# A change to a kernel

A Trainium2 kernel in raw Bass. Each change is traced through the code before it is run; then its result is given, and at the end why.

## The inputs

The reference program's inputs, by name, type and shape:

~~~text
x: float32 [128, 64, 384]
adj: float32 [128, 64, 64]
L0_gnn_W_left: float32 [2, 384, 384]
L0_gnn_W_right: float32 [2, 384, 384]
L0_gnn_W_lin: float32 [2, 384, 384]
L0_gnn_b_lin: float32 [2, 384]
L0_gnn_ln_a: float32 [2, 384]
L0_gnn_ln_b: float32 [2, 384]
L1_gnn_Wl: float32 [2, 384, 384]
L1_gnn_bl: float32 [2, 384]
L1_gnn_Ws: float32 [2, 384, 384]
L1_gnn_bs: float32 [2, 384]
L1_gnn_Wr: float32 [2, 384, 384]
L1_gnn_br: float32 [2, 384]
L1_gnn_ln_w: float32 [2, 384]
L1_gnn_ln_b: float32 [2, 384]
~~~

## The kernel

This version passes the check below. Parts that the changes do not touch are left out, as marked.

~~~python
import numpy as np
import concourse.bass as bass
from concourse import mybir
from contextlib import ExitStack
F32 = mybir.dt.float32
F32R = mybir.dt.float32r
ALU = mybir.AluOpType
ACT = mybir.ActivationFunctionType
AX = mybir.AxisListType
GRAPHS, NODES, D = 128, 64, 384
LAYERS = 2
P = 128
KC = D // P
GT = 4
GROUPS = GRAPHS * NODES // (GT * P)
PAIR = 2
STEPS = GROUPS // PAIR
INST = LAYERS * PAIR
# ... lines 19 to 21 left out
TEMPER = 1.0 / float(np.sqrt(D))
CROSS = -float(2.0 ** 100)
# ... lines 24 to 26 left out
        self.jobs, self.body, self.last = len(body), body, last
        self.ahead = body.index(head[0]) if head else len(body)
# ... lines 29 to 31 left out
        skips = [body.index(name) for name in skips]
# ... lines 33 to 42 left out
        order = self.last if isinstance(step, int) and step == STEPS - 1 else self.body
        return (step + 1) * self.jobs + (order.index(name) + 1)
    def drained(self, name, step):
        return self.done(name, step) + CREDIT
# ... lines 47 to 51 left out
def as_f32(ap):
    return ap.bitcast(F32)
# ... lines 54 to 60 left out
class Core:
    def __init__(self, nc, ctx, next_weights):
        def sb(name, shape, dt=F32):
            return ctx.enter_context(nc.sbuf_tensor("core_" + name, shape, dt))
        def sem(name):
            return ctx.enter_context(nc.semaphore("core_" + name))
        self.ident = sb("ident", [P, P])
        self.W = [[[sb(f"w{l}{m}{s}", [P, KC, D], F32R) for s in range(2)] for m in range(3)] for l in range(LAYERS)]
        self.X = [sb(f"x{g}", [P, GT, D]) for g in range(PAIR)]
# ... lines 70 to 76 stand in the diff
        self.next_x_in, self.next_a_in = sem("next_x_in"), sem("next_a_in")
        self.stored = [sem(f"stored{g}") for g in range(PAIR)]
        self.all_stored = (STEPS + 1) * 16
def network0(nc, core, x, x_t, adj, adj_t, w_left, w_right, w_lin_t, b_lin, ln_a, ln_b, out):
    def plan():
# ... lines 82 to 98 stand in the diff
        def sb(name, shape, dt=F32):
            return ctx.enter_context(nc.sbuf_tensor("n0_" + name, shape, dt))
        def sem(name):
            return ctx.enter_context(nc.semaphore("n0_" + name))
        ident, W, X, O, A, bank, ubank = core.ident, core.W, core.X, core.O, core.A, core.bank, core.ubank
        bias, gain, beta = (sb(n, [P, LAYERS, D]) for n in ("bias", "gain", "beta"))
# ... lines 105 to 107 left out
        HT = [[sb(f"ht{g}{s}", [P, KC, GT * P], F32R) for s in range(2)] for g in range(PAIR)]
        N = [sb(f"n{s}", [P, KC, 2, GT * P], F32R) for s in range(2)]
        HB = sb("hb", [P, SLOTS, D])
        HL = [sb(f"hl{s}", [P, GT, HLW], F32R) for s in range(2)]
        UM = [sb(f"um{k}", [P, 2, 2, P]) for k in range(2)]
        E = sb("e", [P, GT, P])
        PR = [sb(f"p{s}", [P, GT, P], F32R) for s in range(2)]
        half, mhalf = sb("half", [P, GT]), sb("mhalf", [P, GT])
        ST, MV = sb("st", [P, GT, 6]), sb("mv", [P, GT, 2])
        WS, SD, FC = sb("ws", [P, GT]), sb("sd", [P, GT]), sb("fc", [P, GT])
        ST2, MV2, VE = sb("st2", [P, GT, 6]), sb("mv2", [P, GT, 2]), sb("ve", [P, GT])
        RS, NB = ([sb(f"{n}{g}", [P, GT]) for g in range(PAIR)] for n in ("rs", "nb"))
        scratch, scratch2 = sb("scratch", [P, 8]), sb("scratch2", [P, 4, GT])
        raw = [sb(f"raw{i}", [P, KC, D]) for i in range(4)]
        stage = [r[:, :, :] for r in raw] + [o[:, 0:KC, :] for o in O]
        bank_full = sem("bank_full")
        drained = sem("drained")
# ... lines 125 to 127 left out
        ht_hi, n_hi = sem("ht_hi"), sem("n_hi")
        u_full, u_masked, u_added = sem("u_full"), sem("u_masked"), sem("u_added")
        e_done, p_done, p_hi, p_lo = sem("e_done"), sem("p_done"), sem("p_hi"), sem("p_lo")
# ... lines 131 to 133 left out
        v_done = sem("v_done")
        w_in = [[sem(f"w_in{m}{k}") for k in range(KC)] for m in range(len(stage))]
        c_in, w_hi, w_lo, zeroed, made = (sem(n) for n in ("c_in", "w_hi", "w_lo", "zeroed", "made"))
# ... lines 137 to 139 left out
        ag = adj.rearrange("(g t q) j i -> g q j t i", q=2, t=GT)
        atg = adj_t.rearrange("(g t q) i j -> g q i t j", q=2, t=GT)
# ... lines 142 to 147 stand in the diff
            def weight(m, k):
                sp.dma_start(stage[m][:, k], mats[m][0][k * P:(k + 1) * P]).then_inc(w_in[m][k], 16)
            def next_weight(i):
                sp.dma_start(raw[i % len(raw)][:, :, :], core.next_mats[i][0].rearrange("(k p) h -> p k h", p=P)).then_inc(core.next_w_in[i], 16)
# ... lines 152 to 221 left out
        def _(pe):
            pe.wait_ge(made, MADE)
            pe.wait_ge(bank_full, jobs.ahead)
            def start(name, it):
                pe.wait_ge(drained, jobs.free(name, it))
                return bank[jobs.bank_of[name]]
            def head(it, l, g):
                pe.wait_ge(o_ready, it * PAIR + g + 1)
                for c in range(KC):
                    ps = start(("T", l, g, c), it)
                    for t in range(GT):
                        last = pe.transpose(ps[:, t * P:(t + 1) * P], O[g][:, t, c * P:(c + 1) * P], ident[:, :])
                    last.then_inc(bank_full, 1)
# ... lines 235 to 241 stand in the diff
                    if i == 0:
                        if l == 0:
                            pe.wait_ge(xt_lo, (it * PAIR + g) * KC + k + 1)
                        else:
                            pe.wait_ge(drained, jobs.drained(("T", l, g, k), it))
                    if c == 0:
                        weight_ready(l, g, side, k)
# ... lines 249 to 255 stand in the diff
                for k in range(2):
                    pe.wait_ge(u_masked, n * 2 + (k + 1))
                    for t in range(2):
                        cols = slice((2 * k + t) * P, (2 * k + t + 1) * P)
                        for c in range(KC):
                            for j, (a, b) in enumerate(TERMS):
# ... lines 262 to 268 stand in the diff
                for c in range(KC):
# ... lines 270 to 305 stand in the diff
                _, l, kind = mats[m]
                act.wait_ge(w_in[m][k], 16)
                act.activation(W[l][kind][0][:, k, :], stage[m][:, k], ACT.Copy).then_inc(w_hi, 1)
            def next_weight(i):
# ... lines 310 to 314 left out
            def split_x(it, g, c):
                if not (isinstance(it, int) and it == 0):
                    act.wait_ge(bank_full, jobs.done(("H", LAYERS - 1, g, GT - 1), it - 1))
                act.wait_ge(xt_in[c], (it * PAIR + g + 1) * 16)
                act.activation(HT[g][0][:, c, :], F[:, c, :], ACT.Copy).then_inc(ht_hi, 1)
            def split_t(it, l, g):
                for c in range(KC):
                    name = ("T", l, g, c)
                    act.wait_ge(bank_full, jobs.done(name, it))
                    act.activation(HT[g][0][:, c, :], bank[jobs.bank_of[name]][:, :], ACT.Relu).then_inc(ht_hi, 1)
            def split_n(it, l, g):
                for i in range(2 * KC):
                    name = ("N", l, g, i)
                    act.wait_ge(bank_full, jobs.done(name, it))
                    act.activation(N[0][:, i % KC, i // KC, :], bank[jobs.bank_of[name]][:, :], ACT.Copy).then_inc(n_hi, 1)
            def exps(it, l, g):
                n = it * INST + (l * PAIR + g)
                for k in range(2):
                    act.wait_ge(u_added, n * 2 + (k + 1 + 2))
                    act.activation(E[:, 2 * k:2 * k + 2, :], E[:, 2 * k:2 * k + 2, :], ACT.Exp, scale=TEMPER).then_inc(e_done, 1)
            def split_p(it, l, g):
                n = it * INST + (l * PAIR + g)
                for k in range(2):
                    act.wait_ge(p_done, n * 2 + (k + 1 + 2))
                    act.activation(PR[0][:, 2 * k:2 * k + 2, :], E[:, 2 * k:2 * k + 2, :], ACT.Copy).then_inc(p_hi, 1)
            def split_h(it, l, g, t):
                act.wait_ge(drained, jobs.drained(("H", l, g, t), it))
                act.activation(HL[0][:, t, 0:D], HB[:, t % SLOTS, :], ACT.Copy).then_inc(hl_hi, 1)
            def normalise(it, g):
                act.wait_ge(nb_ready, it * PAIR + (g + 1))
                for t in range(GT):
                    ins = act.activation(O[g][:, t, :], O[g][:, t, :], ACT.Identity, bias=NB[g][:, t:t + 1], scale=RS[g][:, t:t + 1])
                ins.then_inc(o_out, 1)
            def body(it, first=False, last=False):
                for k in range(INST):
                    l, g = divmod(k, PAIR)
# ... lines 351 to 367 stand in the diff
                            for c in range(KC):
                                split_weight(m, c)
                    if k == 0 and not first:
                        normalise(it - 1, 1)
# ... lines 372 to 378 stand in the diff
            for m in range(1, HEAD_MATS):
                for c in range(KC):
                    split_weight(m, c)
            body(0, first=True)
# ... lines 383 to 389 stand in the diff
        def _(pool):
            identity(pool, ident, zeroed, made)
# ... lines 392 to 430 left out
            def split_h(it, l, g, t):
                pool.wait_ge(hl_hi, (it * INST + (l * PAIR + g)) * GT + (t + 1))
                pool.tensor_tensor(HL[1][:, t, 0:D], HB[:, t % SLOTS, :], as_f32(HL[0][:, t, 0:D]), ALU.subtract).then_inc(hl_lo, 1)
            def deviation(it, l, g):
                pool.wait_ge(var_ready, it * INST + (l * PAIR + g + 1))
                pool.tensor_tensor(SD[:, :], MV[:, :, 1], half[:, :], ALU.pow).then_inc(sd_ready, 1)
# ... lines 437 to 439 left out
            def body(it, first=False, last=False):
# ... lines 441 to 481 stand in the diff
                _, l, kind = mats[m]
                dve.wait_ge(w_hi, m * KC + k + 1)
                dve.tensor_tensor(W[l][kind][1][:, k, :], stage[m][:, k], as_f32(W[l][kind][0][:, k, :]), ALU.subtract).then_inc(w_lo, 1)
            def next_weight(i):
                _, l, m = core.next_mats[i]
                dve.wait_ge(core.next_w_hi, i + 1)
                dve.tensor_tensor(W[l][m][1][:, :, :], raw[i % len(raw)][:, :, :],
                                  as_f32(W[l][m][0][:, :, :]), ALU.subtract).then_inc(core.next_w_lo, 1)
            def split_x(it, g, c):
                dve.wait_ge(ht_hi, (it * INST + g) * KC + (c + 1))
                dve.tensor_tensor(HT[g][1][:, c, :], F[:, c, :], as_f32(HT[g][0][:, c, :]), ALU.subtract).then_inc(xt_lo, 1)
            dve.memset(scratch[:, 0:1], 0.0).then_inc(drained, CREDIT + jobs.ahead)
# ... lines 494 to 500 stand in the diff
                count[0] += 1
                ins.then_inc(v_done, 1)
                return count[0]
            def own(it, k):
                dve.wait_ge(v_done, it * V_STEPS + k)
            def full(name, it):
                dve.wait_ge(bank_full, jobs.done(name, it))
                return bank[jobs.bank_of[name]]
            def split_t(it, l, g):
                for c in range(KC):
                    ps = full(("T", l, g, c), it)
# ... lines 512 to 522 stand in the diff
                if l == 0:
                    dve.wait_ge(a_free[g], it + 1)
                for k in range(2):
                    dve.wait_ge(u_full, n * 2 + (k + 1))
# ... lines 527 to 537 stand in the diff
                    pair = (t0, t0 + 1)
# ... lines 539 to 546 stand in the diff
                        ins = dve.bn_aggr(MV[:, t, :], ST[:, t, :])
                        if t == GT - 1:
                            ins.then_inc(var_ready, 1)
                        else:
                            a[t] = step(ins)
                    for t in pair:
# ... lines 553 to 566 stand in the diff
                    if l == LAYERS - 1:
                        s[t] = step(ins)
# ... lines 569 to 580 left out
            def final_statistics(now, it, g, s):
# ... lines 582 to 592 left out
                dve.tensor_scalar(VE[:, :], MV2[:, :, 1], 1e-5, None, ALU.add).then_inc(var2_ready, 1)
            def minus_mean(it, g):
# ... lines 595 to 645 stand in the diff
                split_weight(0, c)
# ... lines 647 to 650 left out
            body(0, first=True)
            with dve.Fori(1, STEPS - 1, 1) as it:
# ... lines 653 to 665 stand in the diff
        order = []
        for k in range(INST):
            l, g = divmod(k, PAIR)
            nl, ng = following(k)
# ... lines 670 to 676 left out
    HEAD = [("T", 0, 0, c) for c in range(KC)]
    jobs = Plan(plan(False), plan(True), HEAD, skips=[("C", l, 0, 0) for l in range(LAYERS)])
    BT = 2
    SLOTS = 4
    ctx = ExitStack()
    with ctx:
        def sb(name, shape, dt=F32):
# ... lines 684 to 692 stand in the diff
        HT = [sb(f"ht{g}", [P, 2, KC, GT * P], F32R) for g in range(PAIR)]
# ... lines 694 to 701 stand in the diff
        ES, DG = sb("es", [P, GT, P]), sb("dg", [P, GT])
# ... lines 703 to 705 left out
        ST, MV = sb("st", [P, GT, 6]), sb("mv", [P, GT, 2])
        SS, DEN, D2, VV, FC = (sb(n, [P, GT]) for n in ("ss", "den", "d2", "vv", "fc"))
        ST2, MV2, VE = sb("st2", [P, GT, 6]), sb("mv2", [P, GT, 2]), sb("ve", [P, GT])
        RS, NB = ([sb(f"{n}{g}", [P, GT]) for g in range(PAIR)] for n in ("rs", "nb"))
        scratch, scratch2 = sb("scratch", [P, 12]), sb("scratch2", [P, 4, GT])
        bank_full = sem("bank_full")
# ... lines 712 to 730 stand in the diff
        block = ctx.enter_context(nc.Block())
# ... lines 732 to 761 left out
        def _(pe):
            pe.wait_ge(bank_full, jobs.ahead)
            def start(name, it):
                pe.wait_ge(drained, jobs.free(name, it))
                return bank[jobs.bank_of[name]]
            def head(it, l, g):
# ... lines 768 to 772 left out
                for c in range(KC):
# ... lines 774 to 777 left out
                    last.then_inc(bank_full, 1 + jobs.behind if before_loop else 1)
# ... lines 779 to 810 stand in the diff
                    for c in range(KC):
# ... lines 812 to 826 left out
            def body(it, last=False):
                for k in range(INST):
                    l, g = divmod(k, PAIR)
# ... lines 830 to 836 stand in the diff
                    project(it, l, g, 3, (UPPER,))
# ... lines 838 to 843 left out
                    if on:
                        scores(*ahead)
# ... lines 846 to 852 stand in the diff
            with pe.Fori(0, STEPS - 1, 1) as it:
# ... lines 854 to 856 left out
        def _(act):
            act.activation(identr[:, :], ident[:, :], ACT.Copy).then_inc(identr_made, 1)
            def split_t(it, l, g):
                for c in range(KC):
                    name, step = ("T", l, g, c), it - (l == 0 and g == 0)
                    act.wait_ge(bank_full, jobs.done(name, step))
# ... lines 863 to 885 stand in the diff
                    act.activation(HL[0][:, m, t, 0:D], HB[:, (2 * t + m) % SLOTS, :], ACT.Copy).then_inc(hl_hi, 1)
            def split_p(it, l, g):
                pl, pg = divmod((l * PAIR + g - 1) % INST, PAIR)
                act.wait_ge(em_done, it * INST + (l * PAIR + g + 2))
                act.wait_ge(bank_full, jobs.done(("C", pl, pg, GT - 1), it - (l == 0 and g == 0)))
                act.activation(PR[0][:, :, :, :], EM[:, :, :, :], ACT.Copy).then_inc(p_hi, 1)
# ... lines 892 to 896 left out
            def body(it, first=False, last=False):
                for k in range(INST):
# ... lines 899 to 906 left out
                    if on:
                        split_t(*ahead)
# ... lines 909 to 915 stand in the diff
                    if k == INST - 1:
# ... lines 917 to 923 stand in the diff
                body(it)
            body(STEPS - 1, last=True)
# ... lines 926 to 932 stand in the diff
            pool.wait_ge(made, 1)
            pool.memset(as_f32(HL[1][:, :, :, D:HLW]), 0.0)
# ... lines 935 to 952 left out
            def diagonal(it, l, g):
                n = it * INST + (l * PAIR + g)
# ... lines 955 to 961 stand in the diff
                pool.tensor_tensor(PR[1][:, :, :, :].rearrange("p s t i -> p (s t i)"), EM[:, :, :, :].rearrange("p s t i -> p (s t i)"),
                                   as_f32(PR[0][:, :, :, :]).rearrange("p s t i -> p (s t i)"), ALU.subtract).then_inc(p_lo, 1)
            def deviation(it, l, g):
                pool.wait_ge(var_ready, it * INST + (l * PAIR + g + 1))
                pool.tensor_tensor(FC[:, :], VV[:, :], mhalf[:, :], ALU.pow).then_inc(sd_ready, 1)
# ... lines 967 to 992 left out
        V_RESIDUAL = 4 * GT - 1
        V_STEPS = INST * (3 * GT + 2) + PAIR * V_RESIDUAL
        @block.vector
        def _(dve):
            dve.memset(scratch[:, 0:1], 0.0).then_inc(drained, CREDIT + jobs.ahead)
            for g in range(PAIR):
                dve.memset(scratch[:, 2 + g:3 + g], 0.0).then_inc(stored[g], 16)
            dve.memset(scratch[:, 4:5], 0.0).then_inc(dg_done, 1)
# ... lines 1001 to 1010 stand in the diff
                ins.then_inc(v_done, 1)
                return count[0]
            def own(it, k):
                dve.wait_ge(v_done, it * V_STEPS + k)
            def full(name, it):
                dve.wait_ge(bank_full, jobs.done(name, it))
                return bank[jobs.bank_of[name]]
            def split_t(it, l, g):
                for c in range(KC):
# ... lines 1020 to 1025 left out
                    else:
                        dve.scalar_tensor_tensor(lo, ps[:, :], 0.0, hi, ALU.max, ALU.subtract).then_inc(drained, 1)
# ... lines 1028 to 1043 stand in the diff
                    ps = full(("R", l, g, (t, m)), it)
                    if m == SELF:
# ... lines 1046 to 1050 left out
            def mask_exp(it, l, g):
                n = it * INST + (l * PAIR + g)
# ... lines 1053 to 1061 stand in the diff
                dve.tensor_reduce(DG[:, :], ES[:, :, :], AX.X, ALU.add).then_inc(dg_done, 1)
            def statistics(it, l, g):
# ... lines 1064 to 1121 left out
            def minus_mean(it, g):
                dve.wait_ge(rs_ready, it * PAIR + (g + 1))
                dve.scalar_tensor_tensor(NB[g][:, :], MV2[:, :, 0], -1.0, RS[g][:, :], ALU.mult, ALU.mult).then_inc(nb_ready, 1)
            def body(it, first=False, last=False):
                count[0] = V_RESIDUAL if first else 0
                for k in range(INST):
# ... lines 1128 to 1147 left out
                    if ended:
                        minus_mean(before, 1 - g)
# ... lines 1150 to 1156 stand in the diff
                dve.wait_ge(core.stored[g], core.all_stored)
            body(0, first=True)
# ... lines 1159 to 1170 left out
        core = Core(nc, ctx, (a["L1_gnn_Wl"], a["L1_gnn_Wr"], a["L1_gnn_Ws"]))
# ... lines 1172 to 1195 left out
~~~

## The check

Each version is built for the chip and then run in the instruction-level simulator with its race detector on. The run must end, and the outputs must be finite and agree with the reference within bounds. A version can fail by a data race, a semaphore race, a deadlock, NaN or inf, wrong values, a read of memory that it has not written, or a refusal by the build. The simulator fills memory that was never written with NaN and refuses most reads of bytes that still belong to an earlier tile. The race detector takes semaphore waits and drains, with what follows from them, as order. Queue order serves between TensorE's matmuls and transposes, except in the row-tile case below; on another engine it does not order a compute instruction's write after an earlier compute instruction's read, whatever the distance. It also counts as data races, when nothing orders them, two engines on one PSUM bank and 32-partition quadrant, reads included; two matmuls from different row tiles of one tiling mode into one bank and quadrant; and two Pool instructions in which different Q7 cores both read or both write the same 16 partitions, the cores being counted from each operand's start partition. A wait on an engine's compute instruction covers its earlier compute instructions. Most reads of SBUF or PSUM bytes last written under another tensor's name are refused, padding included.

## Change 1, to the kernel above

~~~diff
--- before.py
+++ after.py
@@ -70,7 +70,8 @@
         self.O = [sb(f"o{g}", [P, GT, D]) for g in range(PAIR)]
         self.A = [sb(f"a{g}", [P, GT, P]) for g in range(PAIR)]
         self.bank = [ctx.enter_context(nc.psum_tensor(f"core_bank{i}", [P, 512], F32)) for i in range(RING)]
-        self.ubank = [ctx.enter_context(nc.psum_tensor(f"core_u{i}", [P, 512], F32)) for i in range(PAIR)]
+        self.upair = ctx.enter_context(nc.psum_tensor("core_u", [P, PAIR, 512], F32))
+        self.ubank = [self.upair[:, i] for i in range(PAIR)]
         self.next_mats = [(next_weights[m][l], l, m) for l in range(LAYERS) for m in range(3)]
         self.next_w_in = [sem(f"next_w_in{m}") for m in range(len(self.next_mats))]
         self.next_w_hi, self.next_w_lo = sem("next_w_hi"), sem("next_w_lo")
@@ -82,17 +83,18 @@
         order = []
         for k in range(INST):
             l, g = divmod(k, PAIR)
-            pl, pg = divmod(k - 1, PAIR)
+            pl, pg = divmod((k - 1) % INST, PAIR)
             nl, ng = following(k)
             order += [("N", l, g, i) for i in range(KC)]
-            order += [("C", pl, pg, t) for t in range(GT)] if k else []
+            order += [("C", pl, pg, t) for t in range(GT)]
             order += [("N", l, g, i) for i in range(KC, 2 * KC)]
             order += [("H", l, g, t) for t in range(GT - 1)]
             order += [("T", nl, ng, c) for c in range(KC)] if nl else []
             order += [("H", l, g, GT - 1)]
-        order += [("C", LAYERS - 1, PAIR - 1, t) for t in range(GT)]
         return order
-    jobs = Plan(plan(), plan(), [], skips=[("H", *divmod(k, PAIR), 0) for k in range(INST)])
+    jobs = Plan(plan(), plan(), [], skips=[("N", *divmod(k, PAIR), 0) for k in range(INST)])
+    def combined(it, l, g):
+        return it + (l * PAIR + g == INST - 1)
     SLOTS = 4
     ctx = ExitStack()
     with ctx:
@@ -142,6 +144,7 @@
         LEFT, RIGHT, LIN = range(3)
         mats = [(w[l], l, kind) for l in range(LAYERS) for kind, w in ((LEFT, w_left), (RIGHT, w_right), (LIN, w_lin_t))]
         HEAD_MATS = len(mats) // LAYERS
+        NEXT_MATS = (range(0, 2), range(2, 3), range(3, len(core.next_mats)))
         block = ctx.enter_context(nc.Block())
         @block.sync
         def _(sp):
@@ -235,7 +238,7 @@
             def weight_ready(l, g, kind, k=KC - 1):
                 if g == 0:
                     pe.wait_ge(w_lo, (l * HEAD_MATS + kind) * KC + k + 1)
-            def project_scores(it, l, g, i):
+            def project_scores(it, l, g, i, absent=0):
                 side, c = i // KC, i % KC
                 ps = start(("N", l, g, i), it)
                 for k in range(KC):
@@ -249,7 +252,7 @@
                     for j, (a, b) in enumerate(TERMS):
                         last = pe.matmul(ps[:, :], lhsT=W[l][side][a][:, k, c * P:(c + 1) * P],
                                          rhs=HT[g][b][:, k, :], start=(k == 0 and j == 0), stop=(k == KC - 1 and j == 2))
-                last.then_inc(bank_full, 1)
+                last.then_inc(bank_full, 1 + absent)
             def scores(it, l, g):
                 n = it * INST + (l * PAIR + g)
                 pe.wait_ge(drained, jobs.drained(("N", l, g, 2 * KC - 1), it))
@@ -262,7 +265,7 @@
                                 last = pe.matmul(ubank[k][:, t * 2 * P:(t + 1) * 2 * P], lhsT=HT[g][a][:, c, cols],
                                                  rhs=N[b][:, c, :, cols], start=(c == 0 and j == 0), stop=(c == KC - 1 and j == 2))
                     last.then_inc(u_full, 1)
-            def project(it, l, g, t):
+            def project(it, l, g, t, absent=0):
                 ps = start(("H", l, g, t), it)
                 if t == 0:
                     weight_ready(l, g, LIN)
@@ -270,36 +273,39 @@
                     for j, (a, b) in enumerate(TERMS):
                         last = pe.matmul(ps[:, 0:D], lhsT=HT[g][a][:, c, t * P:(t + 1) * P],
                                          rhs=W[l][2][b][:, c, :], start=(c == 0 and j == 0), stop=(c == KC - 1 and j == 2))
-                last.then_inc(bank_full, 1)
+                last.then_inc(bank_full, 1 + absent)
             def combine(it, l, g):
                 n = it * INST + (l * PAIR + g)
                 for t in range(GT):
-                    ps = start(("C", l, g, t), it)
+                    ps = start(("C", l, g, t), combined(it, l, g))
                     pe.wait_ge(p_lo, n * 2 + (t // 2 + 1 + 2))
                     pe.wait_ge(hl_lo, n * GT + (t + 1 + SLOTS))
                     for j, (a, b) in enumerate(TERMS):
                         last = pe.matmul(ps[:, 0:HLW], lhsT=PR[a][:, t, :], rhs=HL[b][:, t, :], start=(j == 0), stop=(j == 2))
                     last.then_inc(bank_full, 1)
-            def body(it):
+            def body(it, first=False, last=False):
                 for k in range(INST):
                     l, g = divmod(k, PAIR)
                     nl, ng = following(k)
+                    none_before = first and k == 0
                     for i in range(KC):
-                        project_scores(it, l, g, i)
-                    if k:
-                        combine(it, *divmod(k - 1, PAIR))
+                        project_scores(it, l, g, i, GT if none_before and i == KC - 1 else 0)
+                    if not none_before:
+                        combine(it if k else it - 1, *divmod((k - 1) % INST, PAIR))
                     for i in range(KC, 2 * KC):
                         project_scores(it, l, g, i)
                     project(it, l, g, 0)
+                    project(it, l, g, 1)
                     scores(it, l, g)
-                    project(it, l, g, 1)
                     project(it, l, g, 2)
                     if nl:
                         head(it, nl, ng)
-                    project(it, l, g, 3)
-                combine(it, LAYERS - 1, PAIR - 1)
-            with pe.Fori(0, STEPS, 1) as it:
+                    project(it, l, g, 3, KC if last and k == INST - 1 else 0)
+            body(0, first=True)
+            with pe.Fori(1, STEPS - 1, 1) as it:
                 body(it)
+            body(STEPS - 1, last=True)
+            combine(STEPS - 1, LAYERS - 1, PAIR - 1)
         @block.scalar
         def _(act):
             def split_weight(m, k):
@@ -351,17 +357,15 @@
                     nl, ng = following(k)
                     split_n(it, l, g)
                     split_h(it, l, g, 0)
+                    split_h(it, l, g, 1)
+                    if not nl and not (k and last):
+                        for c in range(KC):
+                            split_x(it + (k == INST - 1), ng, c)
                     exps(it, l, g)
-                    split_h(it, l, g, 1)
                     split_h(it, l, g, 2)
                     if nl:
                         split_t(it, nl, ng)
-                        split_p(it, l, g)
-                    else:
-                        split_p(it, l, g)
-                        if not (k and last):
-                            for c in range(KC):
-                                split_x(it + (k == INST - 1), ng, c)
+                    split_p(it, l, g)
                     split_h(it, l, g, 3)
                     if k == 0 and first:
                         for m in range(HEAD_MATS, len(mats)):
@@ -372,7 +376,8 @@
                     if k == INST - 1:
                         normalise(it, 0)
                     if last and k >= PAIR:
-                        next_weight(k - PAIR)
+                        for i in NEXT_MATS[k - PAIR]:
+                            next_weight(i)
             for c in range(KC):
                 split_x(0, 0, c)
                 split_weight(0, c)
@@ -383,7 +388,7 @@
             with act.Fori(1, STEPS - 1, 1) as it:
                 body(it)
             body(STEPS - 1, last=True)
-            for i in range(PAIR, len(core.next_mats)):
+            for i in NEXT_MATS[PAIR]:
                 next_weight(i)
             normalise(STEPS - 1, 1)
         @block.gpsimd
@@ -441,41 +446,32 @@
                 for k in range(INST):
                     l, g = divmod(k, PAIR)
                     nl, ng = following(k)
-                    if k:
-                        deviation(it, *divmod(k - 1, PAIR))
-                    if k < INST - 1:
-                        split_h(it, l, g, 0)
+                    if k or not first:
+                        deviation(it if k else it - 1, *divmod((k - 1) % INST, PAIR))
+                    split_h(it, l, g, 0)
+                    split_h(it, l, g, 1)
                     add_scores(it, l, g)
-                    if k == INST - 1:
-                        split_h(it, l, g, 0)
-                    if k < INST - 1:
-                        split_h(it, l, g, 1)
                     mask_exp(it, l, g)
-                    if k == INST - 1:
-                        split_h(it, l, g, 1)
-                    else:
-                        split_h(it, l, g, 2)
+                    split_h(it, l, g, 2)
                     split_p(it, l, g)
-                    if k == INST - 1:
-                        split_h(it, l, g, 2)
                     if k == 0 and not first:
                         final_deviation(it - 1, 1)
                     if k == 0:
                         masks(it, 1)
-                    split_h(it, l, g, 3)
                     if k == INST - 1:
                         final_deviation(it, 0)
                         if not last:
                             masks(it + 1, 0)
-                        deviation(it, l, g)
+                    split_h(it, l, g, 3)
             masks(0, 0)
             body(0, first=True)
             with pool.Fori(1, STEPS - 1, 1) as it:
                 body(it)
             body(STEPS - 1, last=True)
+            deviation(STEPS - 1, LAYERS - 1, PAIR - 1)
             final_deviation(STEPS - 1, 1)
-        V_FINISH, V_RESIDUAL = 2, 4 * GT - 1
-        V_STEPS = INST * (3 * GT - 1 + V_FINISH) + PAIR * V_RESIDUAL
+        V_STATISTICS, V_FINISH, V_RESIDUAL = 3 * GT - 1, 2, 4 * GT - 1
+        V_STEPS = INST * (V_STATISTICS + V_FINISH) + PAIR * V_RESIDUAL
         @block.vector
         def _(dve):
             def split_weight(m, k):
@@ -494,7 +490,7 @@
             dve.memset(scratch[:, 1:2], 0.0).then_inc(u_masked, 2)
             for g in range(PAIR):
                 dve.memset(scratch[:, 2 + g:3 + g], 0.0).then_inc(stored[g], 16)
-            dve.memset(scratch[:, 4:5], 0.0).then_inc(v_done, V_FINISH + V_RESIDUAL)
+            dve.memset(scratch[:, 4:5], 0.0).then_inc(v_done, V_STATISTICS + V_FINISH + V_RESIDUAL)
             dve.memset(scratch[:, 5:6], 0.0).then_inc(bank_full, jobs.ahead)
             count = [0]
             def step(ins):
@@ -512,11 +508,11 @@
                     dve.wait_ge(ht_hi, (it * INST + (l * PAIR + g)) * KC + (c + 1))
                     hi, lo = as_f32(HT[g][0][:, c, :]), HT[g][1][:, c, :]
                     dve.scalar_tensor_tensor(lo, ps[:, :], 0.0, hi, ALU.max, ALU.subtract).then_inc(drained, 1)
-            def split_n(it, l, g, i):
+            def split_n(it, l, g, i, absent=0):
                 ps = full(("N", l, g, i), it)
                 dve.wait_ge(n_hi, (it * INST + (l * PAIR + g)) * (2 * KC) + (i + 1))
                 dve.tensor_tensor(N[1][:, i % KC, i // KC, :], ps[:, :], as_f32(N[0][:, i % KC, i // KC, :]),
-                                  ALU.subtract).then_inc(drained, 1)
+                                  ALU.subtract).then_inc(drained, 1 + absent)
             def mask_scores(it, l, g):
                 n = it * INST + (l * PAIR + g)
                 dve.wait_ge(u_added, n * 2 + 2)
@@ -527,11 +523,11 @@
                     dve.tensor_tensor(UM[k][:, :, :, :].rearrange("p t s i -> p (t s i)"), ubank[k][:, :],
                                       SM[g][:, 2 * k:2 * k + 2, :, :].rearrange("p t s i -> p (t s i)"),
                                       ALU.mult).then_inc(u_masked, 1)
-            def add_bias(it, l, g, t):
+            def add_bias(it, l, g, t, absent=0):
                 ps = full(("H", l, g, t), it)
                 dve.wait_ge(hl_lo, (it * INST + (l * PAIR + g)) * GT + (t + 1))
-                dve.tensor_tensor(HB[:, t % SLOTS, :], ps[:, 0:D], bias[:, l, :], ALU.add).then_inc(drained, 1)
-            def statistics(it, l, g):
+                dve.tensor_tensor(HB[:, t % SLOTS, :], ps[:, 0:D], bias[:, l, :], ALU.add).then_inc(drained, 1 + absent)
+            def statistics(now, it, l, g):
                 if l == 0:
                     dve.wait_ge(stored[g], it * 16 + 16)
                 for t0 in range(0, GT, 2):
@@ -539,8 +535,8 @@
                     ps = {t: bank[jobs.bank_of["C", l, g, t]] for t in pair}
                     a = {}
                     for t in pair:
-                        s = step(dve.bn_stats(ST[:, t, :], full(("C", l, g, t), it)[:, 0:D]))
-                    own(it, s)
+                        s = step(dve.bn_stats(ST[:, t, :], full(("C", l, g, t), combined(it, l, g))[:, 0:D]))
+                    own(now, s)
                     for t in pair:
                         step(dve.tensor_scalar(WS[:, t:t + 1], ps[t][:, D:D + 1], 1e-10, 1e-3, ALU.add, ALU.mult))
                     for t in pair:
@@ -553,14 +549,14 @@
                         if t == GT - 1:
                             dve.wait_ge(var_ready, it * INST + (l * PAIR + g + 1))
                         else:
-                            own(it, a[t])
+                            own(now, a[t])
                         dve.scalar_tensor_tensor(O[g][:, t, :], ps[t][:, 0:D], MV[:, t, 0:1], gain[:, l, :],
                                                  ALU.subtract, ALU.mult).then_inc(drained, 1)
             def finish(now, it, l, g):
                 dve.wait_ge(sd_ready, it * INST + (l * PAIR + g + 1))
                 own(now, step(dve.scalar_tensor_tensor(FC[:, :], SD[:, :], float(np.sqrt(D / (D - 1.0))), WS[:, :], ALU.mult, ALU.add)))
                 own(now, step(dve.reciprocal(FC[:, :], FC[:, :])))
-                dve.wait_ge(drained, jobs.drained(("C", l, g, GT - 1), it))
+                dve.wait_ge(drained, jobs.drained(("C", l, g, GT - 1), combined(it, l, g)))
                 s = {}
                 for t in range(GT):
                     ins = dve.scalar_tensor_tensor(O[g][:, t, :], O[g][:, t, :], FC[:, t:t + 1], beta[:, l, :], ALU.mult, ALU.add)
@@ -595,51 +591,42 @@
                 dve.wait_ge(rs_ready, it * PAIR + (g + 1))
                 dve.scalar_tensor_tensor(NB[g][:, :], MV2[:, :, 0], -1.0, RS[g][:, :], ALU.mult, ALU.mult).then_inc(nb_ready, 1)
             def body(it, first=False, last=False):
-                count[0] = V_FINISH + V_RESIDUAL if first else 0
+                count[0] = V_STATISTICS + V_FINISH + V_RESIDUAL if first else 0
                 for k in range(INST):
                     l, g = divmod(k, PAIR)
                     nl, ng = following(k)
+                    none_before = first and k == 0
+                    before = (it if k else it - 1, *divmod((k - 1) % INST, PAIR))
                     ended = {}
-                    split_n(it, l, g, 0)
-                    if k == 0 and not first:
-                        ended = finish(it, it - 1, LAYERS - 1, 1)
-                    for i in range(1, KC):
-                        split_n(it, l, g, i)
-                    if k:
-                        statistics(it, *divmod(k - 1, PAIR))
+                    for i in range(KC):
+                        split_n(it, l, g, i, GT if none_before and i == KC - 1 else 0)
+                    if not none_before:
+                        statistics(it, *before)
                     for i in range(KC, 2 * KC):
                         split_n(it, l, g, i)
-                    if k:
-                        ended = finish(it, it, *divmod(k - 1, PAIR))
-                    if k < INST - 1:
-                        add_bias(it, l, g, 0)
-                    if ended and k == 0:
-                        final_statistics(it, it - 1, 1, ended)
-                    mask_scores(it, l, g)
-                    if k == INST - 1:
-                        add_bias(it, l, g, 0)
+                    if not none_before:
+                        ended = finish(it, *before)
+                    add_bias(it, l, g, 0)
                     add_bias(it, l, g, 1)
-                    add_bias(it, l, g, 2)
-                    if k == INST - 1:
-                        add_bias(it, l, g, 3)
-                    if ended and k:
-                        final_statistics(it, it, 0, ended)
-                    if nl:
-                        split_t(it, nl, ng)
-                    elif not (k and last):
+                    if not nl and not (k and last):
                         for c in range(KC):
                             split_x(it + (k == INST - 1), ng, c)
                     if ended:
-                        minus_mean(it if k else it - 1, 1 - g)
-                    if k < INST - 1:
-                        add_bias(it, l, g, 3)
-                    if k == 0 and first:
+                        final_statistics(it, before[0], before[2], ended)
+                    mask_scores(it, l, g)
+                    add_bias(it, l, g, 2)
+                    if nl:
+                        split_t(it, nl, ng)
+                    if ended:
+                        minus_mean(before[0], before[2])
+                    add_bias(it, l, g, 3, KC if last and k == INST - 1 else 0)
+                    if none_before:
                         for m in range(HEAD_MATS, len(mats)):
                             for c in range(KC):
                                 split_weight(m, c)
                     if last and k >= PAIR:
-                        next_weight(k - PAIR)
-                statistics(it, LAYERS - 1, 1)
+                        for i in NEXT_MATS[k - PAIR]:
+                            next_weight(i)
                 assert count[0] == V_STEPS, (count[0], V_STEPS)
             for c in range(KC):
                 split_x(0, 0, c)
@@ -653,13 +640,13 @@
                 body(it)
             body(STEPS - 1, last=True)
             count[0] = 0
-            next_weight(PAIR)
+            statistics(STEPS, STEPS - 1, LAYERS - 1, 1)
+            next_weight(NEXT_MATS[PAIR][0])
             ended = finish(STEPS, STEPS - 1, LAYERS - 1, 1)
-            next_weight(PAIR + 1)
+            next_weight(NEXT_MATS[PAIR][1])
             final_statistics(STEPS, STEPS - 1, 1, ended)
-            next_weight(PAIR + 2)
+            next_weight(NEXT_MATS[PAIR][2])
             minus_mean(STEPS - 1, 1)
-            next_weight(PAIR + 3)
 def network1(nc, core, x, adj_t, b_upper, b_self, b_lower, ln_w, ln_b, out):
     UPPER, LOWER, SELF = range(3)
     def plan(last):
@@ -684,9 +671,8 @@
             return ctx.enter_context(nc.sbuf_tensor("n1_" + name, shape, dt))
         def sem(name):
             return ctx.enter_context(nc.semaphore("n1_" + name))
-        ident, W, X, O, A, bank, ubank = core.ident, core.W, core.X, core.O, core.A, core.bank, core.ubank
-        identr, ones = sb("identr", [P, P], F32R), sb("ones", [P, P], F32R)
-        cross = sb("cross", [P, BT, 2, P], F32R)
+        ident, W, X, O, A, bank = core.ident, core.W, core.X, core.O, core.A, core.bank
+        identr = sb("identr", [P, P], F32R)
         bias = sb("bias", [P, LAYERS, 3, D])
         gain, beta = (sb(n, [P, LAYERS, D]) for n in ("gain", "beta"))
         AM = [sb(f"am{g}", [P, 3, GT, P]) for g in range(PAIR)]
@@ -694,8 +680,7 @@
         HB = sb("hb", [P, SLOTS, D])
         HL = [sb(f"hl{s}", [P, 2, GT, HLW], F32R) for s in range(2)]
         HS = sb("hs", [P, GT, D])
-        MX, NM, NT = sb("mx", [P, GT]), sb("nm", [P, GT], F32R), sb("nt", [P, GT])
-        SH = sb("sh", [P, GT, P], F32R)
+        MX, NT = sb("mx", [P, GT]), sb("nt", [P, GT])
         HLO = sb("hlo", [P, GT, P], F32R)
         E = sb("e", [P, GT, P])
         EM = sb("em", [P, 2, GT, P])
@@ -712,19 +697,19 @@
         drained = sem("drained")
         x_in, a_in = [core.next_x_in, sem("x_in1")], [core.next_a_in, sem("a_in1")]
         x_free, a_free, stored = ([sem(f"{n}{g}") for g in range(PAIR)] for n in ("x_free", "a_free", "stored"))
-        ht_hi, u_parts, hlo_done, u_full, u_shifted, z_done = (
-            sem(n) for n in ("ht_hi", "u_parts", "hlo_done", "u_full", "u_shifted", "z_done"))
-        shift_ready, e_done, em_done, es_done, dg_done, p_hi, p_lo = (
-            sem(n) for n in ("shift_ready", "e_done", "em_done", "es_done", "dg_done", "p_hi", "p_lo"))
+        ht_hi, u_parts, hlo_done, u_full, z_done, et_full = (
+            sem(n) for n in ("ht_hi", "u_parts", "hlo_done", "u_full", "z_done", "et_full"))
+        em_done, es_done, dg_done, p_hi, p_lo = (
+            sem(n) for n in ("em_done", "es_done", "dg_done", "p_hi", "p_lo"))
         hl_hi, hl_lo = sem("hl_hi"), sem("hl_lo")
         var_ready, sd_ready, o_ready, var2_ready, rs_ready, nb_ready, o_out = (
             sem(n) for n in ("var_ready", "sd_ready", "o_ready", "var2_ready", "rs_ready", "nb_ready", "o_out"))
-        mx_done, nm_done, bias_ready, den_done = (sem(n) for n in ("mx_done", "nm_done", "bias_ready", "den_done"))
+        mx_done, bias_ready, den_done = (sem(n) for n in ("mx_done", "bias_ready", "den_done"))
         v_done = sem("v_done")
         c_in, made = sem("c_in"), sem("made")
         identr_made, cross_made = sem("identr_made"), sem("cross_made")
-        def score(b, part=0):
-            return ubank[b][:, :].rearrange("p (t s i) -> p s t i", t=BT, s=2)[:, part]
+        both = core.upair[:, :, :].rearrange("p b (t s) -> p (b t) s", t=BT)
+        high, low = both[:, :, 0:P], both[:, :, P:2 * P]
         xg = x.rearrange("(g t p) d -> g p t d", p=P, t=GT)
         og = out.rearrange("(g t p) d -> g p t d", p=P, t=GT)
         atg = adj_t.rearrange("(g t q) i j -> g q i t j", q=2, t=GT)
@@ -779,32 +764,26 @@
             def score_parts(it, l, g):
                 for c in range(KC):
                     pe.wait_ge(drained, jobs.drained(("T", l, g, c), it - (l == 0 and g == 0)))
-                    for b in range(GT // BT):
-                        if c == 0:
-                            pe.matmul(ubank[b][:, :], lhsT=identr[:, :], rhs=cross[:, :, :, :].rearrange("p t s i -> p (t s i)"),
-                                      start=True, stop=True)
-                        for t in range(b * BT, (b + 1) * BT):
-                            cols = slice(t * P, (t + 1) * P)
-                            last = pe.matmul(ubank[b][:, t % BT * 2 * P:(t % BT + 1) * 2 * P], lhsT=HT[g][:, 0, c, cols],
-                                             rhs=HT[g][:, :, c, cols], start=False, stop=(c == KC - 1), skip_group_check=True)
+                    for t in range(GT):
+                        cols = slice(t * P, (t + 1) * P)
+                        last = pe.matmul(both[:, t], lhsT=HT[g][:, 0, c, cols], rhs=HT[g][:, :, c, cols],
+                                         start=(c == 0 and t % BT == 0), stop=(c == KC - 1), skip_group_check=True)
                 last.then_inc(u_parts, 1)
             def scores(it, l, g):
                 pe.wait_ge(hlo_done, it * INST + (l * PAIR + g + 1))
                 for b in range(GT // BT):
-                    pe.matmul(score(b), lhsT=identr[:, :], rhs=HLO[:, b * BT:(b + 1) * BT, :],
+                    tiles = slice(b * BT, (b + 1) * BT)
+                    pe.matmul(high[:, tiles], lhsT=identr[:, :], rhs=HLO[:, tiles, :],
                               start=False, stop=True, skip_group_check=True)
                     for t in range(b * BT, (b + 1) * BT):
-                        last = pe.matmul(score(b)[:, t % BT, :], lhsT=HLO[:, t, :], rhs=identr[:, :],
+                        last = pe.matmul(high[:, t], lhsT=HLO[:, t, :], rhs=identr[:, :],
                                          start=False, stop=True, skip_group_check=True)
                 last.then_inc(u_full, 1)
-            def shift(it, l, g):
-                n = it * INST + (l * PAIR + g)
-                pe.wait_ge(shift_ready, n + 1)
-                pe.wait_ge(z_done, n + 1)
-                for b in range(GT // BT):
-                    last = pe.matmul(score(b), lhsT=ones[:, :], rhs=SH[:, b * BT:(b + 1) * BT, :],
-                                     start=False, stop=True, skip_group_check=True)
-                last.then_inc(u_shifted, 1)
+            def turn(it, l, g):
+                pe.wait_ge(z_done, it * INST + (l * PAIR + g + 1))
+                for t in range(GT):
+                    last = pe.transpose(high[:, t], E[:, t, :], ident[:, :])
+                last.then_inc(et_full, 1)
             def project(it, l, g, t, which=(UPPER, LOWER, SELF)):
                 for m in which:
                     ps = start(("R", l, g, (t, m)), it)
@@ -830,7 +809,7 @@
                     ahead = (it + (k == INST - 1), *following(k))
                     on = not (last and k == INST - 1)
                     project(it, l, g, 0, (UPPER,))
-                    shift(it, l, g)
+                    turn(it, l, g)
                     project(it, l, g, 0, (LOWER, SELF))
                     project(it, l, g, 1)
                     project(it, l, g, 2)
@@ -846,7 +825,7 @@
                     combine(it, l, g, range(1, GT))
             head(0, 0, 0)
             pe.wait_ge(identr_made, 1)
-            pe.wait_ge(cross_made, 2)
+            pe.wait_ge(cross_made, 1)
             score_parts(0, 0, 0)
             scores(0, 0, 0)
             pe.wait_ge(made, 1)
@@ -863,23 +842,18 @@
                     act.activation(HT[g][:, 0, c, :], bank[jobs.bank_of[name]][:, :], ACT.Relu if l else ACT.Copy).then_inc(ht_hi, 1)
             def copy_hlo(it, l, g):
                 act.wait_ge(u_parts, it * INST + (l * PAIR + g + 1))
-                for b in range(GT // BT):
-                    ins = act.activation(HLO[:, b * BT:(b + 1) * BT, :], score(b, 1), ACT.Copy)
+                for q in range(2):
+                    own = slice(q * NODES, (q + 1) * NODES)
+                    ins = act.activation(HLO[own, :, own], low[own, :, own], ACT.Copy)
                 ins.then_inc(hlo_done, 1)
-            def row_sums(it, l, g):
+            def exps(it, l, g):
                 n = it * INST + (l * PAIR + g)
                 act.wait_ge(es_done, n + 1)
                 act.wait_ge(bias_ready, n + 1)
                 for t in range(GT):
-                    ins = act.activation(E[:, t, :], score(t // BT)[:, t % BT, :], ACT.Exp, scale=TEMPER, bias=NT[:, t:t + 1],
+                    ins = act.activation(E[:, t, :], high[:, t], ACT.Exp, scale=TEMPER, bias=NT[:, t:t + 1],
                                          accum_out=Z[g][:, t:t + 1])
                 ins.then_inc(z_done, 1)
-            def exps(it, l, g):
-                n = it * INST + (l * PAIR + g)
-                act.wait_ge(u_shifted, n + 1)
-                for b in range(GT // BT):
-                    ins = act.activation(E[:, b * BT:(b + 1) * BT, :], score(b), ACT.Exp, scale=TEMPER)
-                ins.then_inc(e_done, 1)
             def split_r(it, l, g, t, which=(UPPER, LOWER)):
                 for m in which:
                     act.wait_ge(drained, jobs.drained(("R", l, g, (t, m)), it))
@@ -909,7 +883,6 @@
                     split_r(it, l, g, 3, (LOWER,))
                     if on:
                         copy_hlo(*ahead)
-                        row_sums(*ahead)
                         exps(*ahead)
                     if k == 0 and not first:
                         normalise(it - 1, 1)
@@ -917,7 +890,6 @@
                         normalise(it, 0)
             split_t(0, 0, 0)
             copy_hlo(0, 0, 0)
-            row_sums(0, 0, 0)
             exps(0, 0, 0)
             body(0, first=True)
             with act.Fori(1, STEPS - 1, 1) as it:
@@ -926,7 +898,6 @@
             normalise(STEPS - 1, 1)
         @block.gpsimd
         def _(pool):
-            pool.memset(as_f32(ones[:, :]), 1.0)
             pool.memset(scratch2[:, 0, :], 0.0).then_inc(p_lo, 1)
             pool.memset(scratch2[:, 1, :], 0.0).then_inc(es_done, 1)
             pool.memset(mhalf[:, :], -0.5).then_inc(made, 1)
@@ -955,7 +926,7 @@
                 if l == 0:
                     pool.wait_ge(a_free[g], it + 1)
                 pool.wait_ge(dg_done, n + 1)
-                pool.wait_ge(e_done, n + 1)
+                pool.wait_ge(z_done, n + 1)
                 pool.tensor_tensor(ES[:, :, :], E[:, :, :], AM[g][:, 2], ALU.mult).then_inc(es_done, 1)
             def split_p(it, l, g):
                 pool.wait_ge(p_hi, it * INST + (l * PAIR + g + 1))
@@ -1001,10 +972,8 @@
             dve.memset(scratch[:, 5:6], 0.0).then_inc(em_done, 1)
             dve.memset(scratch[:, 8:9], 0.0).then_inc(v_done, V_RESIDUAL)
             dve.memset(scratch[:, 9:10], 0.0).then_inc(bank_full, jobs.ahead)
-            dve.memset(as_f32(cross[:, :, :, :]), 0.0).then_inc(cross_made, 1)
-            dve.wait_ge(cross_made, 1)
-            dve.memset(as_f32(cross[0:NODES, :, 0, NODES:P]), CROSS)
-            dve.memset(as_f32(cross[NODES:P, :, 0, 0:NODES]), CROSS).then_inc(cross_made, 1)
+            dve.memset(as_f32(HLO[0:NODES, :, NODES:P]), CROSS)
+            dve.memset(as_f32(HLO[NODES:P, :, 0:NODES]), CROSS).then_inc(cross_made, 1)
             count = [0]
             def step(ins):
                 count[0] += 1
@@ -1028,16 +997,9 @@
             def maxima(it, l, g):
                 n = it * INST + (l * PAIR + g)
                 dve.wait_ge(u_full, n + 1)
-                for b in range(GT // BT):
-                    ins = dve.tensor_reduce(MX[:, b * BT:(b + 1) * BT], score(b), AX.X, ALU.max)
-                ins.then_inc(mx_done, 1)
+                dve.tensor_reduce(MX[:, :], high, AX.X, ALU.max).then_inc(mx_done, 1)
                 dve.wait_ge(mx_done, n + 1)
-                dve.tensor_scalar(NM[:, :], MX[:, :], -1.0, None, ALU.mult).then_inc(nm_done, 1)
-                dve.wait_ge(nm_done, n + 1)
-                dve.tensor_scalar(NT[:, :], as_f32(NM[:, :]), TEMPER, None, ALU.mult).then_inc(bias_ready, 1)
-                for t in range(GT):
-                    ins = dve.tensor_scalar(SH[:, t, :], ident[:, :], as_f32(NM[:, t:t + 1]), None, ALU.mult)
-                ins.then_inc(shift_ready, 1)
+                dve.tensor_scalar(NT[:, :], MX[:, :], -TEMPER, None, ALU.mult).then_inc(bias_ready, 1)
             def add_bias(it, l, g, t, which=(UPPER, LOWER, SELF)):
                 n = it * INST + (l * PAIR + g)
                 for m in which:
@@ -1053,9 +1015,9 @@
                 if l == 0:
                     dve.wait_ge(a_free[g], it + 1)
                 dve.wait_ge(p_lo, n + 1)
-                dve.wait_ge(e_done, n + 1)
+                dve.wait_ge(et_full, n + 1)
                 for side in (UPPER, LOWER):
-                    ins = dve.tensor_tensor(EM[:, side], E[:, :, :], AM[g][:, side], ALU.mult)
+                    ins = dve.tensor_tensor(EM[:, side], high, AM[g][:, side], ALU.mult)
                 ins.then_inc(em_done, 1)
             def diagonal(it, l, g):
                 dve.wait_ge(es_done, it * INST + (l * PAIR + g + 2))
@@ -1150,7 +1112,6 @@
                     statistics(it, l, g)
                 assert count[0] == V_STEPS, (count[0], V_STEPS)
             split_t(0, 0, 0)
-            dve.wait_ge(made, 1)
             maxima(0, 0, 0)
             dve.wait_ge(c_in, 16 * 5 * LAYERS)
             for g in range(PAIR):
~~~

### Trace

1. Hunks in order.
 - Core: `upair` [P, 2, 512] replaces two `core_u` banks; `ubank[i]` becomes a slice of it.
 - Network 0 plan: C of instance k-1 moves into k modulo INST, skips move to N, and `combined` is added.
 - `NEXT_MATS` is added.
 - PE: `absent` increments, project 1 before `scores`, first/loop/last bodies, trailing `combine`.
 - ACT: `split_h` 1 and `split_x` before `exps`; next weights grouped 2/1/3.
 - Pool: `deviation` moves to the next instance, `split_h` 3 goes last.
 - DVE: v_done preset, `absent` on drained, reordered body, trailing statistics.
 - Network 1: `ones`, `cross`, `SH`, `NM`, e_done, u_shifted and shift_ready go. CROSS moves into HLO. One exp remains, and a PE transpose `turn` writes E back into `high`.

2. Plan count. Each k has 6 N, 4 C and 4 H; following(k) is taken as the next instance modulo INST, so two of the k add 3 T. That is 62 jobs a step, and four skips make 66. With RING 6 (the ring size is left out) that is a whole number of turns, as with the former four skips.
 PE issues N0-2, C, N3-5, H0, H1, (scores), H2, T, H3. DVE drains split_n 0-2, statistics, split_n 3-5, add_bias 0, 1, 2, split_t, add_bias 3. Both match the plan.

3. Do the missing C jobs of step 0 shift the counts? N2 increments bank_full by `1 + absent` = 5, so the count goes from jobs+2 to jobs+7. N3 is index 7, done at jobs+8, which it reaches. Drained does the same through `split_n(..., GT ...)`.
 At the end H3 adds 1+KC = 4. That stands for N0-2 of step STEPS, so the trailing C0 reaches (STEPS+1)*62+4, which is `done` of index 3 at `combined` = STEPS. The DVE side adds KC in `add_bias(it, l, g, 3, ...)`. Closed.

4. v_done. Statistics has 4 bn_stats, 4 WS and 3 aggregates = 11; finish has 2; the residual has 15. The four trips add 28, 13, 13, 28 = 82, and V_STEPS = 4*13+30 = 82. The first body starts at 28 and the preset memset adds 28. The tail resets count to 0 and calls `own(STEPS, s)`. The assert holds.

5. Can network 0 deadlock? Middle trip k=1.
 - PE combine(0) needs p_lo and hl_lo of instance 0; Pool issues `split_h` 3 of instance 0 at the end of its body 0, before it waits in `deviation(0)`.
 - DVE statistics(0) raises var_ready, Pool writes SD, DVE finish continues, then add_bias 0 and 1.
 - PE has H0 and H1 before `scores`, so both DVE adds are fed before `mask_scores`.
 - ACT split_h 0 and 1 feed Pool before `add_scores`, and `exps` follows.
 - DVE add_bias 2 follows mask_scores and PE H2 follows scores.
 - Trip k=0 and k=3: minus_mean waits rs_ready from Pool after split_p. That needs ACT's split_h 2 and split_p, fed by add_bias 2, earlier on DVE. At k=3 Pool's split_h 3 waits after final_deviation and masks; neither needs it.
 - head at k=1 needs o_ready of (0,0), from finish earlier in the same DVE trip.
 No cycle in the printed lines.

6. Does DVE `split_x` before `final_statistics` close a cycle through the loads? ACT waits `xt_in[c]`, and SP lines 152 to 221 are left out. If a transposed load stood behind an X load waiting on final_statistics, it would hang. The printed code does not show that; it stays a residual risk.
 HT reuse is ordered: ACT waits `done(("H", LAYERS-1, g, GT-1), it-1)`, and DVE waits ht_hi.

7. Buffers of network 0.
 - SD: rewritten by deviation(k) after var_ready(k), which DVE raises after finish(k-1) read it.
 - WS: rewritten after `own(now, s)`, a wait on a later DVE instruction that covers the earlier reads.
 - HL: split_h(k) waits drained H(k), behind H(k) on PE, behind combine(k-1). PR: split_p(k) descends from scores(k), also behind combine(k-1).
 - O as weight stage: the DVE reads at the end of trip 0 precede the bn_stats whose v_done is waited before O is written in trip 1.

8. Next weights. ACT and DVE both run 0,1 at k=2, 2 at k=3, then 3,4,5. Mats 0-2 are layer 0, whose last PE use is k=1; ACT has already waited drained of H(k=2). Mats 3-5 come after split_h of the last H3. Four raw buffers hold 0-3; reloads 4 and 5 rest on SP lines left out.

9. Network 1 views. `p b (t s) -> p (b t) s` has strides 512 and 256, so it merges into [P, 4, 256]. `both[:, t]` is 256 columns in one bank; `high[:, tiles]` stays in bank b. DVE and ACT reads over two banks are strided reads, and the Trainium skill's page "Advanced Engine Details and Errata" permits one instruction over several PSUM banks.
 Start flags: t=0 and t=2 at c=0 clear a whole bank's bits, and t=1, 3 then overwrite, as "PSUM — Partial Sum Buffer" states. All later ones accumulate.

10. CROSS. HLO off-diagonal quarters are memset once by DVE; cross_made 1 on the second covers the first, and PE waits it. ACT writes only `HLO[own, :, own]`. Identity times HLO plus HLO transposed adds 2*CROSS = -2^101 to the cross-graph scores; in-graph ones get both low parts. The maximum comes from the graph's own columns, and exp of the others is 0. Finite throughout.

11. Meaning of `turn`. Formerly the column j was shifted by max_j. Scores are symmetric, so that was the transpose of exp(S - max_i). The transpose of the new E is therefore the same EM. The diagonal product on Pool uses untransposed E, equal on the diagonal; the names `diagonal` and DG support a diagonal mask. Operands: fp32 E, fp32 ident, fp32 PSUM output, legal.

12. Order around `turn`.
 - z_done covers ACT's reads of `high` and, via bias_ready, DVE's maxima.
 - mask_exp waits et_full.
 - E rewritten by exps(n+1): es_done covers Pool; bias_ready(n+1) descends from u_full(n+1), behind turn(n) on PE.
 - MX and NT: maxima(n+1) waits u_full(n+1), behind hlo_done(n+1), behind exps(n) on ACT.
 - HLO rewrite waits u_parts, behind scores on PE.

13. Can score_parts(n+1) overwrite `high` while mask_exp(n) reads? It waits drained of the T jobs, raised by DVE split_t. A wait on DVE covers earlier DVE instructions, so order holds if mask_exp(n) precedes split_t(n+1). Lines 1128 to 1147 are left out. ACT's split_p(n) waits em_done too, and its place before split_t(ahead) is also left out. Nothing printed contradicts the order.

14. Removed `dve.wait_ge(made, 1)`: maxima no longer read ident, and mhalf is read on Pool, so no printed DVE read depends on it. Removed e_done waits become z_done and et_full.

15. Weighing: counts, bank order and semantics close. The riskiest new access is mask_exp reading `high` in PSUM; its start closes by `dve.wait_ge(et_full, n + 1)`, its end by the drained wait in score_parts, subject to unseen order. The SP queue is the second unseen dependency. The forecast is a pass, with a race as the likeliest alternative.

Verdict before the run: it passes the check (chance of passing: 75 in 100).

### Result

The version passed the check. It also gave the right result on a Trainium2 chip.

## Why change 1 passed

A near version deadlocked:

~~~text
DeadlockException: Deadlock detected!
simulate(): machine quiescent with 13 timeline(s) still parked — deadlock:
  Core 0: DVE waits for PL, PL waits for ACT, ACT waits for DVE.
  The program has branches, so an instruction said to be still to come may never run.
  Core 0: DVE is stuck at I-4096 (TensorScalarPtr, kernel.py:592): n0_rs_ready (Sem141) is 0 and must be >= 1. PL I-3400 (TensorTensor, kernel.py:444) would add 1, but comes 1 instruction after I-3398, where PL is stuck; 5 more instructions would add to it.
  Core 0: PL is stuck at I-3398 (TensorTensor, kernel.py:438): n0_hl_hi (Sem135) is 15 and must be >= 16. ACT I-2810 (Activation, kernel.py:348) would
~~~

From that version to this one:

~~~diff
--- before.py
+++ after.py
@@ -459,9 +459,9 @@
                     if k == 0:
                         masks(it, 1)
-                    split_h(it, l, g, 3)
                     if k == INST - 1:
                         final_deviation(it, 0)
                         if not last:
                             masks(it + 1, 0)
+                    split_h(it, l, g, 3)
             masks(0, 0)
             body(0, first=True)
~~~

The place where it could most easily have broken is the last instance of a network 0 step. In DVE's `body`, `minus_mean(before[0], before[2])` waits for rs_ready and stands ahead of `add_bias(it, l, g, 3, ...)`. Pool's `final_deviation(it, 0)` raises rs_ready. ACT's `split_h` waits for drained of H3, which that `add_bias` raises, and Pool's `split_h(it, l, g, 3)` waits for ACT's hl_hi. Pool must therefore run `final_deviation(it, 0)` before `split_h(it, l, g, 3)`, and the passing version puts that `split_h` last.

The near version puts it before. In step 0, k = 3, Pool's wait is (0*4 + 3)*4 + 4 = 16; the message has hl_hi at 15 with PL stuck at I-3398. DVE, stuck at I-4096, needs rs_ready 0*2 + 1 = 1 and finds 0; PL I-3400 would add it, one instruction after I-3398. The message is cut off at ACT I-2810; likely ACT waits for drained of H3, since "ACT waits for DVE" is printed. The rule is from the code and the message: each engine runs its stream in order, so these three waits close a ring. At k = 0 both versions already have `final_deviation(it - 1, 1)` first.

The trace in hindsight. The forecast was right. Step 5 decided it: it places Pool's `split_h` 3 after `final_deviation` and masks at k = 3, which is the order the near version lacks. Its words "neither needs it" rest on the bodies of `final_deviation` and `masks`, both left out. The recounts hold: 62 jobs, 66 with skips, bank_full at jobs+7 after N2, and 28 + 13 + 13 + 28 = 82.

Steps 2, 6, 8 and 13 rested partly on left-out lines: the ring size, the order of loads on SP, the reloads of raw buffers, and the place of mask_exp before the next split_t. The pass settles these for the check: no hang and no race was reported. The right result on the chip is one observation there.

To carry over. When a reorder moves one engine's wait for a late job past its signal for an earlier one, write each engine's order for the last instance side by side. Check that every signal another engine awaits before producing that job is issued ahead of the wait.
